# A change to a kernel

A Trainium2 kernel in raw Bass. Each change is traced through the code before it is run; then its result is given, and at the end why.

## The inputs

The reference program's inputs, by name, type and shape:

~~~text
x: float32 [2, 1024, 256]
ctx_1024: float32 [2, 154, 256]
mask_BxS2_bf1: bool [2, 154]
mask_Bx1xSxS2_if1: int32 [2, 1, 1024, 154]
L0_attn_W_DKV: float32 [256, 64]
L0_attn_W_UK: float32 [64, 256]
L0_attn_W_UV: float32 [64, 256]
L0_attn_W_UQ: float32 [256, 256]
L0_attn_W_O: float32 [256, 256]
L0_xattn_gm: float32 [256]
L0_xattn_bm: float32 [256]
L0_xattn_gl: float32 [256]
L0_xattn_bl: float32 [256]
L0_xattn_Wq: float32 [256, 1024]
L0_xattn_Wk: float32 [256, 1024]
L0_xattn_Wv: float32 [256, 1024]
L0_xattn_Wo: float32 [1024, 256]
L0_ffn_router_w: float32 [256, 8]
L0_ffn_router_b: float32 [8]
L0_ffn_expert_w: float32 [8, 256, 256]
L0_ffn_expert_b: float32 [8, 256]
L1_attn_Wqkv: float32 [768, 256]
L1_attn_bqkv: float32 [768]
L1_attn_Wproj: float32 [256, 256]
L1_attn_bproj: float32 [256]
L1_xattn_Wq: float32 [256, 256]
L1_xattn_bq: float32 [256]
L1_xattn_Wk: float32 [256, 256]
L1_xattn_bk: float32 [256]
L1_xattn_Wv: float32 [256, 256]
L1_xattn_bv: float32 [256]
L1_xattn_Wo: float32 [256, 256]
L1_xattn_bo: float32 [256]
L1_ffn_w_gate: int32 [768, 256]
L1_ffn_w_up: int32 [768, 256]
L1_ffn_w_down: int32 [256, 768]
L2_attn_in_proj_w: float32 [256, 1024]
L2_attn_conv_w: float32 [512, 4]
L2_attn_conv_b: float32 [512]
L2_attn_x_proj_w: float32 [512, 48]
L2_attn_dt_proj_w: float32 [16, 512]
L2_attn_dt_proj_b: float32 [512]
L2_attn_A_log: float32 [512, 16]
L2_attn_D: float32 [512]
L2_attn_out_proj_w: float32 [512, 256]
L2_attn_ln_g: float32 [256]
L2_attn_ln_b: float32 [256]
L2_attn_ff_w1: float32 [256, 1024]
L2_attn_ff_b1: float32 [1024]
L2_attn_ff_w2: float32 [1024, 256]
L2_attn_ff_b2: float32 [256]
L2_xattn_w_sim: float32 [768]
L2_xattn_b_sim: float32 [1]
L2_xattn_W_qv: float32 [1024, 256]
L2_xattn_b_qv: float32 [256]
L2_ffn_ln1_w: float32 [256]
L2_ffn_ln2_w: float32 [256]
L2_ffn_wq: float32 [256, 256]
L2_ffn_wk: float32 [256, 256]
L2_ffn_wv: float32 [256, 256]
L2_ffn_wo: float32 [256, 256]
L2_ffn_gate_w: float32 [8, 256]
L2_ffn_w1: float32 [8, 512, 256]
L2_ffn_w2: float32 [8, 256, 512]
L2_ffn_w3: float32 [8, 512, 256]
L3_attn_W_DQ: float32 [128, 16]
L3_attn_W_UQ: float32 [16, 128]
L3_attn_W_DKV: float32 [256, 16]
L3_attn_W_UKV: float32 [32, 256]
L3_attn_W_QR: float32 [64, 16]
L3_attn_W_KR: float32 [64, 16]
L3_attn_W_O: float32 [16, 16]
L3_attn_q_norm_w: float32 [16]
L3_attn_k_norm_w: float32 [16]
L3_xattn_Wq: float32 [256, 256]
L3_xattn_Wk: float32 [256, 256]
L3_xattn_Wv: float32 [256, 256]
L3_xattn_Wo: float32 [256, 256]
L3_xattn_bo: float32 [256]
L3_ffn_wq: float32 [256, 256]
L3_ffn_bq: float32 [256]
L3_ffn_wk: float32 [256, 256]
L3_ffn_bk: float32 [256]
L3_ffn_wv: float32 [256, 256]
L3_ffn_bv: float32 [256]
L3_ffn_wo: float32 [256, 256]
L3_ffn_bo: float32 [256]
L3_ffn_ln1_g: float32 [256]
L3_ffn_ln1_b: float32 [256]
L3_ffn_ln2_g: float32 [256]
L3_ffn_ln2_b: float32 [256]
L3_ffn_wr: float32 [256, 8]
L3_ffn_w1: float32 [8, 256, 1024]
L3_ffn_b1: float32 [8, 1024]
L3_ffn_w2: float32 [8, 1024, 256]
L3_ffn_b2: float32 [8, 256]
~~~

## The kernel

This version passes the check below. Parts that the changes do not touch are left out, as marked.

~~~python
from contextlib import ExitStack
import numpy as np
import concourse.bass as bass
from concourse import mybir
F32 = mybir.dt.float32
BF16 = mybir.dt.bfloat16
I32 = mybir.dt.int32
U8 = mybir.dt.uint8
F32R = mybir.dt.float32r
ALU = mybir.AluOpType
ACT = mybir.ActivationFunctionType
AX = mybir.AxisListType
NEG = -1e30
S = 1024
NT = 16
KC = 154
D = 256
# ... lines 18 to 30 left out
    def then_inc(self, mark, key):
        if self.inst is None:
            assert key not in mark.at, key
            mark.n += mark.unit
            mark.at[key] = mark.n
        else:
            self.inst.then_inc(mark.sem, mark.unit)
# ... lines 38 to 40 left out
    def wait_ge(self, mark, key):
        if self.real is not None and self.past.get(id(mark), 0) < mark.at[key]:
            self.past[id(mark)] = mark.at[key]
            self.real.wait_ge(mark.sem, mark.at[key])
# ... lines 45 to 52 left out
    def matmul(self, *a, **k):
        return Step(self.real and self.real.matmul(*a, **k))
    def transpose(self, *a, **k):
        return Step(self.real and self.real.transpose(*a, **k))
    def activation(self, *a, **k):
        return Step(self.real and self.real.activation(*a, **k))
    def tensor_tensor(self, *a, **k):
        return Step(self.real and self.real.tensor_tensor(*a, **k))
# ... lines 61 to 89 left out
    def take(self, dims, dt=F32, p0=0, p1=128):
        n = int(np.prod(dims))
        off = self.at
        self.at += n if dt in (F32, I32, F32R) else (n + 1) // 2
        assert self.at <= self.hi, (self.at, self.hi)
        return self.view(off, dims, dt, p0, p1)
    def clear(self):
        self.at = self.lo
class Kernel:
    def __init__(self, nc, ctx, ins, out):
# ... lines 100 to 103 left out
        with nc.sbuf_tensor("SC", [128, TOT - LOW], F32) as SC:
            self.SC = SC
        with nc.sbuf_tensor("QB", [128, QBW], F32R) as QB:
# ... lines 107 to 109 left out
        self.PS = ctx.enter_context(nc.psum_tensor("PS", [128, 8, 512], F32))
        self.split_scratch = False
        self.mm = Mark(ctx.enter_context(nc.semaphore("s_pe_results")))
        self.av = Mark(ctx.enter_context(nc.semaphore("s_act_results")))
        self.vv = Mark(ctx.enter_context(nc.semaphore("s_dve_results")))
# ... lines 115 to 120 left out
        self.scr = Heap(self.view, LOW, TOT)
        take = self.fixed.take
        self.X = take([NT, D])
        self.XNT = take([2, 2048])
# ... lines 125 to 136 left out
        dram = lambda name, rows: nc.dram_tensor(name, (rows, D), F32, kind="Internal").ap()
# ... lines 138 to 171 left out
    def __init__(self, K, heap, name, dt=F32):
# ... lines 173 to 182 left out
class Norm(Stage):
    def __init__(self, K, tag, steps, mul=None, add=None, heap=None, weights=None):
        self.K, self.tag, self.steps, self.mul, self.add, self.weights = K, tag, steps, mul, add, weights
# ... lines 186 to 189 left out
        for kind, _, _, _ in steps:
# ... lines 191 to 193 left out
            else:
                self.st.append((None, heap.take([NT]), heap.take([NT]), heap.take([NT])))
                self.sq.append(heap.take([2, D]))
# ... lines 197 to 207 left out
    def root(self, e, r, g):
        vv, av, tag = self.K.vv, self.K.av, self.tag
        kind, src, _, eps = self.steps[r]
        st, mv, sd, rs = self.st[r]
        s_ = slice(4 * g, 4 * g + 4)
        if kind == "rms":
            e.wait_ge(av, (tag, r, "ms", 4 * g + 3))
            e.tensor_scalar(sd[:, s_], mv[:, s_], 1.0 / D, eps, ALU.mult, ALU.add).then_inc(vv, (tag, r, "var", g))
# ... lines 216 to 224 left out
    def scale(self, e, r, g):
        vv, tag = self.K.vv, self.tag
        kind, src, dst, _ = self.steps[r]
# ... lines 228 to 232 left out
        for i in range(4 * g, 4 * g + 4):
            if kind == "ln":
                m = e.tensor_scalar(dst[:, i, :], src[:, i, :], mv[:, i, 0:1], rs[:, i:i + 1], ALU.subtract, ALU.mult)
# ... lines 236 to 238 left out
    def tick_dve(self, e, t):
        for r, (kind, _, _, _) in enumerate(self.steps):
# ... lines 241 to 254 left out
        K, tag = self.K, self.tag
# ... lines 256 to 262 left out
        K, tag, sd = self.K, self.tag, self.st[r][2]
        e.wait_ge(K.vv, (tag, r, "var", g))
        e.activation(sd[:, 4 * g:4 * g + 4], sd[:, 4 * g:4 * g + 4], ACT.Sqrt).then_inc(K.av, (tag, r, "sd", g))
    def tick_act(self, e, t):
        for r, (kind, _, _, _) in enumerate(self.steps):
# ... lines 268 to 274 left out
    def act_turned(self, e, k):
        K, tag = self.K, self.tag
        if self.weights is not None:
            e.wait_ge(self.weights.ready, "all")
        for c in range(2):
            e.wait_ge(K.mm, (tag, "turn", k, c))
            dst, src = K.XNT[:, c, 512 * k:512 * k + 512], K.PS[:, 2 * k + c, :]
# ... lines 282 to 299 left out
        K, tag = self.K, self.tag
# ... lines 301 to 314 left out
class Project(Stage):
    next = None
    def __init__(self, K, tag, O, wo, dst):
        self.K, self.tag, self.O, self.wo, self.dst = K, tag, O, wo, dst
# ... lines 319 to 321 left out
    def pe(self, e):
        K, tag = self.K, self.tag
# ... lines 324 to 332 left out
        for k in range(4):
# ... lines 334 to 336 left out
            for g in range(2):
                if k >= 2:
                    e.wait_ge(K.vv, (tag, "sum", k - 2, g))
                for z in range(2):
                    i = 4 * k + 2 * g + z
                    for c in range(2):
                        t = e.matmul(K.PS[:, 4 + 2 * (k % 2) + g, 256 * z:256 * z + 256], K.XNT[:, c, 128 * i:128 * i + 128], self.wo(c),
# ... lines 344 to 350 left out
    def act(self, e):
        K, tag = self.K, self.tag
        for k in range(4):
            for c in range(2):
                e.wait_ge(K.mm, (tag, "turn", k, c))
                e.activation(K.XNT[:, c, 512 * k:512 * k + 512], K.PS[:, (2 * k + c) % 4, :], ACT.Copy).then_inc(K.av, (tag, "T", k, c))
# ... lines 357 to 361 left out
        K, tag = self.K, self.tag
# ... lines 363 to 374 left out
class AddBias(Stage):
    def __init__(self, K, tag, dst, bias, ready=None):
        self.K, self.tag, self.dst, self.bias, self.ready = K, tag, dst, bias, ready
    def pool(self, e):
        if self.ready is not None:
            e.wait_ge(self.ready, "all")
        for k in range(4):
            v = self.dst[:, 4 * k:4 * k + 4, :]
            e.tensor_tensor(v, v, bc(self.bias.unsqueeze(1), [128, 4, D]), ALU.add).then_inc(self.K.gv, (self.tag, k))
# ... lines 384 to 386 left out
        self.K, self.name = K, name
# ... lines 388 to 408 left out
        K.last.done = K.tail.done
    return norm
class Attention(Stage):
    has_post = False
    lead = 0.3
    def __init__(self, K, tag, KV, causal):
        self.K, self.tag, self.KV, self.causal = K, tag, KV, causal
        scr = K.scr
# ... lines 417 to 423 left out
        self.O = scr.take([NT, D])
# ... lines 425 to 438 left out
    def place(self):
# ... lines 440 to 462 left out
        for at, _, p in line:
# ... lines 464 to 466 left out
        for pieces in self.slots:
            order += pieces
# ... lines 469 to 476 left out
    def spread(self, pieces, a, b, rank=0):
        n = len(pieces)
        return [(a + (b - a) * k / n, rank, p) for k, p in enumerate(pieces)]
    def prep(self, s):
        splits = [("split", s, w) for w in range(len(self.work))]
        turns = [[("turn", s, w, z) for z in range(2) if self.work[w][2 + z]] for w in range(len(self.work))]
        pieces = splits[0:2]
        for k in range(len(self.work)):
            pieces += splits[k + 2:k + 3] + turns[k]
        return pieces
# ... lines 487 to 492 left out
    def bank(self, p):
        return 5 + self.use[p] % 3
# ... lines 495 to 497 left out
        K, tag = self.K, self.tag
# ... lines 499 to 528 left out
    def qkv(self, e, s, w, ps):
        K = self.K
# ... lines 531 to 536 left out
        else:
            src, lo, hi = (lambda c: K.XNT[:, c, r0:r0 + 128]), 0, 384 if hk else 128
# ... lines 539 to 542 left out
        K, tag, PS = self.K, self.tag, self.K.PS
# ... lines 544 to 594 left out
        _, u, i, half = p
# ... lines 596 to 604 left out
        K, tag, PS = self.K, self.tag, self.K.PS
# ... lines 606 to 626 left out
        K, tag = self.K, self.tag
# ... lines 628 to 652 left out
        K, tag, PS = self.K, self.tag, self.K.PS
# ... lines 654 to 702 left out
        _, s, w, z = p
# ... lines 704 to 711 left out
    def act(self, e):
        K, tag, PS = self.K, self.tag, self.K.PS
# ... lines 714 to 716 left out
        for n, (u, t) in enumerate(self.steps):
# ... lines 718 to 731 left out
        K, tag = self.K, self.tag
# ... lines 733 to 737 left out
        K, tag = self.K, self.tag
        _, s, w = p
# ... lines 740 to 750 left out
    def dve_piece(self, e, p):
        K, tag, PS = self.K, self.tag, self.K.PS
        if p[0] == "split":
# ... lines 754 to 763 left out
            if not self.hi_on_pool(s):
                e.wait_ge(K.av, (tag, "hi", s, w))
                e.tensor_tensor(a[0:rows, lo:hi], a[0:rows, lo:hi], ST[0:rows, lo:hi, :, 0:16], ALU.subtract).then_inc(K.vv, (tag, "rest", s, w))
# ... lines 767 to 778 left out
        elif p[0] == "fin1":
# ... lines 780 to 791 left out
            e.tensor_tensor(Mst[:, :, :, 1], self.nm, Mst[:, :, :, 0], ALU.subtract).then_inc(K.vv, (tag, "fin1", u))
# ... lines 793 to 810 left out
    def dve(self, e):
# ... lines 812 to 814 left out
        for pieces in self.slots:
            for p in pieces:
                self.dve_piece(e, p)
        self.dve_piece(e, ("out", len(self.units) - 1))
    def fill(self, e):
        K, tag = self.K, self.tag
        zero = self.vE + self.ST + self.Mst
        for k, v in enumerate(zero):
            e.memset(v, 0.0).then_inc(K.gv, (tag, "zero", k))
        full, part = self.KV // 128, self.KV % 128
        if part:
            for k, v in enumerate(self.P):
                e.memset(v, 0.0).then_inc(K.gv, (tag, "zero P", k))
        e.wait_ge(K.gv, (tag, "zero", len(zero) - 1))
        for k, v in enumerate(self.vh):
            e.memset(v[:, 0:full, :, 16:17], 1.0).then_inc(K.gv, (tag, "one", k))
            if part:
                e.memset(v[0:part, full, :, 16:17], 1.0).then_inc(K.gv, (tag, "one part", k))
        for k, v in enumerate(self.ST):
            e.memset(v[:, 1, :, QH:QM], 1.0).then_inc(K.gv, (tag, "one k", k) if k < 2 else (tag, "filled"))
    def pool_piece(self, e, p):
        K, tag = self.K, self.tag
        if p[0] != "split":
            return
        _, s, w = p
# ... lines 840 to 843 left out
        if self.hi_on_pool(s):
# ... lines 845 to 853 left out
            e.tensor_tensor(a[0:rows, lo:hi], a[0:rows, lo:hi], ST[0:rows, lo:hi, :, 0:16], ALU.subtract).then_inc(K.gv, (tag, "rest", s, w))
# ... lines 855 to 861 left out
        if hq:
            e.wait_ge(K.gv, (tag, "mid q", s, w))
            m = e.tensor_tensor(self.slot(ST, rows, 0, [5]), a[0:rows, 0], self.slot(ST, rows, 0, [3]), ALU.subtract)
            m.then_inc(K.gv, (tag, "lo q" if hk else "parts", s, w))
        if hk:
            e.wait_ge(K.gv, (tag, "mid k", s, w))
            e.tensor_tensor(self.slot(ST, rows, 1, [2]), a[0:rows, 1], self.slot(ST, rows, 1, [1]), ALU.subtract).then_inc(K.gv, (tag, "parts", s, w))
    def pool(self, e):
        for p in self.first:
            self.pool_piece(e, p)
        for pieces in self.slots:
            for p in pieces:
# ... lines 874 to 904 left out
        self.K = K
        self.c, self.x, self.t = K.load("d_const"), K.load("d_x"), K.load("d_ctx")
    def sp(self, e):
        K = self.K
# ... lines 909 to 914 left out
        K = self.K
# ... lines 916 to 932 left out
class LatentAttention(Attention):
# ... lines 934 to 937 left out
    def qkv(self, e, s, w, ps):
        b, hh = s // 2, s % 2
        r0 = b * S + 128 * self.work[w][0]
        for c in range(2):
            e.matmul(ps[:, 0:128], self.K.XNT[:, c, r0:r0 + 128], self.uq[:, c, 128 * hh:128 * hh + 128], start=c == 0, stop=c == 1)
        t0, p = r0 - b * S, slice(64 * b, 64 * b + 64)
        return e.matmul(ps[:, 128:384], self.ckv[p, t0:t0 + 128], self.ukv[p, hh, :], start=True, stop=True)
class Latent(Stage):
    def __init__(self, K, tag, dkv, ckv):
        self.K, self.tag, self.dkv, self.ckv = K, tag, dkv, ckv
    def pe(self, e):
        K = self.K
        for k in range(4):
            for c in range(2):
                t = e.matmul(K.PS[0:64, k, :], self.dkv[:, c, :], K.XNT[:, c, 512 * k:512 * k + 512], start=c == 0, stop=c == 1)
            t.then_inc(K.mm, (self.tag, k))
    def act(self, e):
        K = self.K
# ... lines 956 to 959 left out
        K = self.K
# ... lines 961 to 968 left out
    K.tail = Project(K, "o0", att.O, rows_of(w.to[:, 1152:1664]), K.X)
# ... lines 970 to 972 left out
class Router:
    def __init__(self, K, tag):
        self.K, self.tag = K, tag
        take = K.scr.take
        self.l = take([NT, 8])
        self.mx, self.p, self.s, self.r = take([NT]), take([NT, 8]), take([NT]), take([NT])
    def pe_logits(self, e, wr, bias, norm=None):
        K = self.K
        for i in range(NT):
# ... lines 982 to 984 left out
            for c in range(2):
                t = e.matmul(o, K.XNT[:, c, 128 * i:128 * i + 128], wr(c), start=c == 0, stop=c == 1 and bias is None)
# ... lines 987 to 990 left out
        K = self.K
# ... lines 992 to 994 left out
    def dve_softmax(self, e):
        K, vv, tag = self.K, self.K.vv, self.tag
        e.tensor_reduce(self.mx, self.l, AX.X, ALU.max).then_inc(vv, (tag, "lmax"))
        e.wait_ge(vv, (tag, "lmax"))
        e.tensor_tensor(self.p, self.l, bc(self.mx.unsqueeze(2), [128, NT, 8]), ALU.subtract).then_inc(vv, (tag, "l-max"))
# ... lines 1000 to 1010 left out
        vv, key = self.K.vv, lambda k: (self.tag, what, k)
# ... lines 1012 to 1028 left out
        K, st = self.K, self.stage
# ... lines 1030 to 1035 left out
        for k in range(1, 4):
            self.act_turned(e, k)
    def dve(self, e):
        e.memset(self.stage.wide, 0.0).then_inc(self.K.vv, "2 pad 0")
        super().dve(e)
class TopOne(Stage):
    next = None
    def __init__(self, K):
        self.K, self.w = K, K.W[2]
        self.done = (K.vv, ("2 sum", 4 * NT - 1, 1))
        w = self.w.to
# ... lines 1047 to 1052 stand in the diff
        take = K.scr.take
        self.mx, self.sc, self.oh = take([NT]), take([NT, 8]), take([NT, 8])
        self.G = take([NT, 8])
        self.GT = take([2, 4, 128])
        self.wide, self.lt, self.bb, self.one = take([2, 32]), take([512]), take([8]), take([1])
        self.norm = EarlyLogits(K, "n2", [layer(K.X, take([NT, D]))], self)
    def bank(self, n):
        return 2 + n % 6
    def sums(self, e, g):
        e.wait_ge(self.K.vv, ("2 sum", 16 * g + 15, 1))
        e.wait_ge(self.K.vv, ("2 bias", g, 1))
    def sp(self, e):
        e.dma_start(self.eb, self.K.ins["pk2e"]).then_inc(self.eb_ready, "all")
    def pe_logits(self, e, g):
        K = self.K
# ... lines 1068 to 1070 left out
        for c in range(2):
            t = e.matmul(K.PS[32 * g:32 * g + 32, 0, :], self.wide[:, c, :], K.XNT[:, c, 512 * g:512 * g + 512], start=c == 0, stop=c == 1,
# ... lines 1073 to 1075 left out
        K = self.K
# ... lines 1077 to 1085 left out
        K = self.K
# ... lines 1087 to 1096 left out
    def pe(self, e):
        K, PS = self.K, self.K.PS
# ... lines 1099 to 1102 left out
        e.wait_ge(self.w.ready, "all")
        e.matmul(PS[:, 2, 0:8], K.ones[0:1, 0:128], self.rb, start=True, stop=True).then_inc(K.mm, "2 bb")
        self.pe_logits(e, 3)
        e.wait_ge(K.av, "2 lt")
        for j in range(4):
            t = e.transpose(PS[:, 1, 128 * j:128 * j + 128], self.lt[:, 128 * j:128 * j + 128], K.ident)
        t.then_inc(K.mm, "2 logits")
        for i in range(NT):
            for e2 in range(4):
                n = 4 * i + e2
                if n >= 6:
# ... lines 1114 to 1122 stand in the diff
            if i % 4 == 2:
                self.pe_bias(e, i // 4)
        if self.next is not None:
            for k in range(4):
                if k == 0:
                    e.wait_ge(K.vv, ("2 bias", 3, 1))
                else:
                    last = max(n for n in range(4 * NT) if self.bank(n) == 2 * k + 1)
                    e.wait_ge(K.vv, ("2 sum", last, 1))
                    last = max(n for n in range(4 * NT) if self.bank(n) == 2 * k)
                    e.wait_ge(K.vv, ("2 sum", last, 1))
                self.next.pe_turn(e, k)
    def act(self, e):
        K = self.K
        e.wait_ge(K.mm, "2 bb")
        e.activation(self.bb, K.PS[:, 2, 0:8], ACT.Copy).then_inc(K.av, "2 bb")
        for g in range(4):
            e.wait_ge(K.mm, ("2 by expert", g))
# ... lines 1141 to 1146 stand in the diff
                e.wait_ge(K.mm, ("2 bias", k - 2, 1))
            e.activation(self.GT[0:8, k % 2], K.PS[0:8, 0, :].rearrange("p (j n) -> p j n", j=4), ACT.Copy).then_inc(K.av, ("2 GT", k))
            if self.next is not None:
                self.next.tick_act(e, k)
        if self.next is not None:
            for k in range(4):
                self.next.act_turned(e, k)
    def dve_bias(self, e, k):
        K = self.K
        for j2 in range(2):
# ... lines 1157 to 1159 left out
    def dve(self, e):
        K, X, G, PS = self.K, self.K.X, self.G, self.K.PS
# ... lines 1162 to 1171 left out
        for i in range(NT):
            if i % 4 == 3:
                e.wait_ge(K.vv, ("2 sum", 4 * i - 1, 1))
                self.dve_bias(e, i // 4)
                e.wait_ge(K.vv, ("2 bias", i // 4, 1))
            for e2 in range(4):
                n = 4 * i + e2
                e.wait_ge(K.mm, ("2 experts", n))
                for k in range(2):
                    if e2 > 0 or k > 0:
# ... lines 1182 to 1187 stand in the diff
            for k in range(4, 4 + self.next.lag):
                self.next.tick_dve(e, k)
def stages_2(K):
    st = TopOne(K)
    K.tail = st
    return [st.norm, st]
class BatchAttention(Stage):
    def __init__(self, K):
        self.K, self.w = K, K.W[3]
        w = self.w.to
        self.wqkv = w[:, 0:1536].rearrange("p (c n) -> p c n", c=2)
        self.wo = rows_of(w[:, 1536:2048])
        take = K.scr.take
# ... lines 1201 to 1203 left out
        self.pr = [take([2, 2, D]) for _ in range(2)]
# ... lines 1205 to 1207 left out
        self.O = take([NT, D])
    def sp(self, e):
        e.dma_start(self.rows, self.K.ins["pk3r"]).then_inc(self.rows_ready, "all")
    def pe(self, e):
        K, PS = self.K, self.K.PS
        e.wait_ge(self.w.ready, "all")
        for i in range(8):
            for b in range(2):
                for z in range(2):
# ... lines 1217 to 1220 left out
                    for c in range(2):
                        t = e.matmul(PS[:, bank, 0:hi - lo], K.XNT[:, c, b * S + 128 * i:b * S + 128 * i + 128], self.wqkv[:, c, lo:hi],
# ... lines 1223 to 1228 left out
    def dve(self, e):
        K, PS, vv = self.K, self.K.PS, self.K.vv
        e.wait_ge(self.rows_ready, "all")
        for i in range(8):
# ... lines 1233 to 1250 left out
            e.tensor_tensor(sc, sc, bc(mx.unsqueeze(2), [128, 2, 2, 16]), ALU.subtract).then_inc(vv, ("3 s-max", i))
# ... lines 1252 to 1261 left out
            e.wait_ge(vv, ("3 pv", i, 1))
            e.wait_ge(K.gv, ("3 pv", i, 1))
            for r in range(2):
                e.tensor_tensor(self.O[:, 8 * r + i, :], pr[:, r, 0], pr[:, r, 1], ALU.add).then_inc(vv, ("3 o", i, r))
    def pool(self, e):
        K = self.K
        for i in range(8):
            x = i % 2
            V = self.qk[x][:, :, 512:768]
            e.wait_ge(K.vv, ("3 p", i))
            for c in range(2):
# ... lines 1273 to 1278 stand in the diff
    return [norm, Meet(K, "n3"), AddBias(K, "bias3", K.X, st.rows[:, 768:1024], st.rows_ready), st,
            Meet(K, "a3"), K.tail]
class Row(Stage):
    def __init__(self, K, name, n, heap=None):
        self.to, self.src, self.ready = (heap or K.scr).take([n]), K.ins[name], K.load(f"d_{name}")
    def sp(self, e):
        e.dma_start(self.to, self.src).then_inc(self.ready, "all")
def stages_4(K):
    w = K.W[4]
    row = Row(K, "pk4r", 1024)
# ... lines 1289 to 1291 left out
    norm = follow(K, Norm(K, "n4", [layer(K.X, K.view(LOW + 1024, [NT, D]))]))
    K.tail = Project(K, "o4", att.O, rows_of(w.to[:, 1536:2048]), K.X)
    K.early = Early()
# ... lines 1295 to 1306 left out
class NormParts(Norm):
# ... lines 1308 to 1312 left out
        K, tag = self.K, self.tag
# ... lines 1314 to 1316 left out
    def dve_turned(self, e):
        K, tag = self.K, self.tag
        for k in range(4):
            for c in range(2):
                s_ = slice(512 * k, 512 * k + 512)
                e.wait_ge(K.av, (tag, "hi", k, c))
                e.tensor_tensor(self.lo[:, c, s_], K.PS[:, 2 * k + c, :], self.hi[:, c, s_].bitcast(F32), ALU.subtract).then_inc(K.vv, (tag, "lo", k, c))
class Whole(Stage):
    def __init__(self, K, w):
        self.K, self.w, self.to = K, w, K.view(w.at, [w.n], F32R)
    def dve(self, e):
        e.wait_ge(self.w.ready, "all")
        for k in (0, 2):
            s_ = slice(1536 * k, 1536 * k + 1536)
            e.tensor_copy(self.to[:, s_], self.w.to[:, s_]).then_inc(self.K.vv, ("whole", k))
    def act(self, e):
        s_ = slice(1536, 3072)
        e.wait_ge(self.w.ready, "all")
        e.activation(self.to[:, s_], self.w.to[:, s_], ACT.Copy).then_inc(self.K.av, ("whole", 1))
class Swiglu(Stage):
# ... lines 1337 to 1339 left out
        self.K, self.tag, self.nf, self.norm, self.wg, self.wu, self.wd = K, tag, nf, norm, wg, wu, wd
        take = K.scr.take
# ... lines 1342 to 1347 left out
    def pe(self, e):
        K, tag, PS, nf, x = self.K, self.tag, self.K.PS, self.nf, self.norm
# ... lines 1350 to 1364 left out
        e.wait_ge(K.vv, ("whole", 2))
        e.wait_ge(K.av, ("whole", 1))
        for k in range(4):
            e.wait_ge(K.vv, (x.tag, "lo", k, 1))
            for f in range(nf):
# ... lines 1370 to 1373 left out
                for z, w in ((0, self.wg), (1, self.wu)):
                    if n >= 2:
                        e.wait_ge(K.av, (tag, "silu", n - 2)) if z == 0 else e.wait_ge(K.vv, (tag, "h", n - 2))
                    for c in range(2):
                        for p, part in enumerate((x.hi, x.lo)):
                            t = e.matmul(PS[:, 2 * y + z, :], w(f, c), part[:, c, 512 * k:512 * k + 512], start=c + p == 0, stop=c + p == 2)
# ... lines 1380 to 1386 left out
    def act(self, e):
        K, tag, nf = self.K, self.tag, self.nf
        def high(n):
# ... lines 1390 to 1394 left out
        for n in range(4 * nf):
# ... lines 1396 to 1400 left out
            if n > 0:
                high(n - 1)
        high(4 * nf - 1)
        if self.next is not None:
            self.next.act_all(e)
    def dve(self, e):
        K, tag, X, nf = self.K, self.tag, self.K.X, self.nf
# ... lines 1408 to 1413 left out
        def low(n):
            k, f = divmod(n, nf)
            e.wait_ge(K.av, (tag, "hi", n))
            e.tensor_tensor(self.h[k % 2][1][:, f, :], self.full[n % 2], self.h[k % 2][0][:, f, :].bitcast(F32), ALU.subtract).then_inc(K.vv, (tag, "lo", k, f))
        for n in range(4 * nf):
# ... lines 1419 to 1425 left out
            if n > 0:
                low(n - 1)
# ... lines 1428 to 1431 left out
        low(4 * nf - 1)
# ... lines 1433 to 1439 left out
def stages_5(K):
    w = K.W[5]
    whole = Whole(K, w)
    wg = whole.to[:, 0:1536].rearrange("p (c n) -> p c n", c=2)
    wu = whole.to[:, 1536:3072].rearrange("p (c n) -> p c n", c=2)
    wd = whole.to[:, 3072:4608].rearrange("p (f n) -> p f n", f=6)
    take = K.scr.take
    h = [[take([6, 512], F32R) for _ in range(2)] for _ in range(2)]
    norm = NormParts(K, "n5", K.X, K.view(K.scr.at + 8352, [NT, D]))
    take([160 + NT * D])
    follow(K, norm)
    if K.early is not None:
        K.early.list.append(whole)
        whole = Early()
    K.tail = Swiglu(K, "ffn5", 6, norm, h, lambda f, c: wg[:, c, 128 * f:128 * f + 128], lambda f, c: wu[:, c, 128 * f:128 * f + 128], lambda f: wd[:, f, :])
    return [whole, norm, K.tail]
class CrossNorm(Stage):
    def __init__(self, K, big):
        self.K, self.big = K, big
        self.ct = K.view(big.ct_at, [4, D])
        take = K.scr.take
# ... lines 1461 to 1464 left out
        K, g = self.K, self.big
# ... lines 1466 to 1475 left out
    def dve(self, e):
        K, g, ct = self.K, self.big, self.ct
# ... lines 1478 to 1494 left out
        for i in range(4):
            e.tensor_scalar(ct[:, i, :], ct[:, i, :], self.mv[:, i, 0:1], self.rs[:, i:i + 1], ALU.subtract, ALU.mult).then_inc(K.vv, ("1 ctx xn", i))
    def pe(self, e):
        K = self.K
# ... lines 1499 to 1506 left out
        self.K, self.big = K, big
        self.ct, self.mk8, self.ready = ctx.ct, ctx.mk8, ctx.ready
    def sp(self, e):
        K, ctx = self.K, self.K.ins["ctx"]
# ... lines 1511 to 1516 left out
        K, g = self.K, self.big
# ... lines 1518 to 1535 left out
class BigCross(Stage):
# ... lines 1537 to 1540 left out
    def __init__(self, K):
        self.K = K
# ... lines 1543 to 1550 left out
        for y in range(3):
            for z, n in ((0, S), (1, S + KC)):
                for part in (self.hi, self.lo):
                    part[z].append(K.RR[:, at:at + n])
                    at += n
        take = K.scr.take
# ... lines 1557 to 1603 left out
        self.banks, self.before = {}, {}
# ... lines 1605 to 1638 left out
        K = self.K
# ... lines 1640 to 1646 left out
    def bank(self, p):
        return self.K.PS[:, self.banks[p][0], :]
# ... lines 1649 to 1654 left out
    def pe_piece(self, e, p):
        K, PS = self.K, self.K.PS
# ... lines 1657 to 1659 left out
        if p[0] == "proj":
# ... lines 1661 to 1663 left out
            for c in range(2):
                src = K.XNT[:, c, b * S + at:b * S + at + n] if at < S else self.fT[:, c, KC * b:KC * b + KC]
                m = e.matmul(self.bank(p)[:, 0:n], (self.wk if z else self.wq)[:, c, 128 * j:128 * j + 128], src, start=c == 0, stop=c == 1)
            m.then_inc(K.mm, p)
        elif p[0] == "v":
            _, pr, i = p
            b, j = pr // 8, pr % 8
            for t in range(4 * i, min(4 * i + 4, 10)):
                n = self.rows[t]
                for c in range(2):
                    src = K.XNT[:, c, b * S + 128 * t:b * S + 128 * t + 128] if t < 8 else self.fT[:, c, KC * b + 128 * (t - 8):KC * b + 128 * (t - 8) + n]
# ... lines 1675 to 1696 left out
    def wait_high(self, e, pr, i):
        e.wait_ge(self.K.av, ("1 high", pr, i))
    def pe_max(self, e, p):
        K, PS = self.K, self.K.PS
        _, pr, i = p
        Q, Kh = self.hi[0][pr % 3], self.hi[1][pr % 3]
        halves = (slice(0, 64), slice(64, 128))
        if i < 16:
# ... lines 1705 to 1707 left out
            for j, r in enumerate(halves):
                m = e.matmul(PS[:, 5 + j, :], Q[r, 128 * qt:128 * qt + 128], Kh[r, 512 * k:512 * k + 512], start=True, stop=True)
        else:
            self.wait_high(e, pr, 3)
            for x, qt in enumerate(self.context[i - 16]):
                self.wait_high(e, pr, 0 if qt < 4 else 4)
                for j, r in enumerate(halves):
                    e.matmul(PS[:, 5 + j, KC * x:KC * x + KC], Q[r, 128 * qt:128 * qt + 128], Kh[r, S:S + KC], start=True, stop=False)
                for j, r in enumerate(halves):
                    m = e.matmul(PS[:, 5 + j, KC * x:KC * x + KC], self.mQ[r, :], self.aK[pr // 8][r, S:S + KC], start=False, stop=True)
        m.then_inc(K.mm, p)
    def pe_scores(self, e, pr, d, z):
        K, PS = self.K, self.K.PS
# ... lines 1721 to 1726 left out
        for x, (k, q) in enumerate(terms):
            for j, r in enumerate((slice(0, 64), slice(64, 128))):
# ... lines 1729 to 1731 left out
        K = self.K
# ... lines 1733 to 1748 left out
        K = self.K
# ... lines 1750 to 1769 left out
    def act_piece(self, e, p):
        K = self.K
        if p is None:
            return
        if p[0] == "proj":
# ... lines 1775 to 1778 left out
            e.activation(self.hi[z][pr % 3][:, at:at + n], self.bank(p)[:, 0:n], ACT.Copy).then_inc(K.av, ("1 high", pr, i))
# ... lines 1780 to 1807 left out
        K, PS = self.K, self.K.PS
# ... lines 1809 to 1823 left out
    def dve_piece(self, e, p):
        K, PS, X = self.K, self.K.PS, self.K.X
        if p is None:
            return
        if p[0] == "proj":
# ... lines 1829 to 1831 left out
            e.wait_ge(K.av, ("1 high", pr, i))
            e.tensor_tensor(self.lo[z][pr % 3][:, at:at + n], self.bank(p)[:, 0:n], self.hi[z][pr % 3][:, at:at + n].bitcast(F32),
                            ALU.subtract).then_inc(K.vv, p)
# ... lines 1835 to 1844 left out
        elif p[0] == "fin1":
# ... lines 1846 to 1856 left out
            e.tensor_tensor(self.Mst[:, :, 1:128:64], nm, self.Mst[:, :, 0:128:64], ALU.subtract).then_inc(K.vv, p)
# ... lines 1858 to 1865 left out
        K = self.K
# ... lines 1867 to 1880 left out
        K = self.K
# ... lines 1882 to 1885 left out
        K = self.K
# ... lines 1887 to 1919 left out
        K = self.K
# ... lines 1921 to 1933 left out
def stages_1(K):
    K.split_scratch = True
    K.scr.at = LOW + RRW
# ... lines 1937 to 1939 left out
    K.scr.at = big.xn_at
    xn = K.scr.take([NT, D])
    K.scr.at = end
    norm = follow(K, Norm(K, "n1", [layer(K.X, xn), layer(xn, xn)], mul=lambda c: big.g[:, 0, c:c + 1], add=lambda c: big.g[:, 1, c:c + 1], weights=K.W[1][0]))
    K.split_scratch = False
    both = ("pe", "act", "dve", "pool")
    return [Wait(K.W[1][0].ready, both), Wait(K.W[1][1].ready, both), BigRows(K, big, ctx), norm, Meet(K, "n1"), ctx, Meet(K, "ctx1"), big]
class Mamba(Stage):
    passes = 4
    def __init__(self, K):
        self.K = K
# ... lines 1951 to 1963 left out
        take = K.scr.take
        self.ud, self.du = [take([4, S]) for _ in range(2)], take([4, S])
        self.MO = take([NT, D])
# ... lines 1967 to 1987 left out
        self.flip = Norm(K, "6 flip", [layer(K.X, K.view(self.da_at, [NT, D]))], heap=Heap(K.view, dg_at, dg_at + 1024))
# ... lines 1989 to 1997 left out
    def pe_xz(self, e, sq, chunk, half, bank):
        K, b = self.K, sq % 2
        for c in range(2):
            t = e.matmul(K.PS[:, bank, :], self.inp[:, c, 128 * chunk:128 * chunk + 128],
                         K.XNT[:, c, b * S + 512 * half:b * S + 512 * half + 512], start=c == 0, stop=c == 1)
        return t
    def pe_xp(self, e, sq, c):
        K = self.K
# ... lines 2006 to 2015 left out
        K, PS = self.K, self.K.PS
# ... lines 2017 to 2025 left out
        K = self.K
# ... lines 2027 to 2037 left out
        K = self.K
# ... lines 2039 to 2046 left out
        K = self.K
# ... lines 2048 to 2055 left out
        K = self.K
# ... lines 2057 to 2064 left out
        K = self.K
# ... lines 2066 to 2081 left out
        K = self.K
# ... lines 2083 to 2096 left out
        K = self.K
# ... lines 2098 to 2113 left out
        K, PS = self.K, self.K.PS
# ... lines 2115 to 2137 left out
        K = self.K
# ... lines 2139 to 2206 left out
        K, x = self.K, c % 2
# ... lines 2208 to 2215 left out
        K, u = self.K, self.u(sq)
# ... lines 2217 to 2219 left out
        K = self.K
# ... lines 2221 to 2224 left out
        K = self.K
# ... lines 2226 to 2231 left out
        K = self.K
# ... lines 2233 to 2235 left out
        K = self.K
# ... lines 2237 to 2245 left out
        K = self.K
# ... lines 2247 to 2250 left out
        K = self.K
# ... lines 2252 to 2260 left out
        K = self.K
# ... lines 2262 to 2270 left out
        K = self.K
# ... lines 2272 to 2280 left out
        K = self.K
# ... lines 2282 to 2286 left out
        K = self.K
# ... lines 2288 to 2293 left out
    def act_flip(self, e):
        K = self.K
# ... lines 2296 to 2299 left out
        for k in range(4):
            for c in range(2):
                e.wait_ge(K.mm, ("6 z", 1, 1, 3))
                e.wait_ge(K.mm, ("6 flip", "turn", k, c))
                e.activation(K.XNT[:, c, 512 * k:512 * k + 512], K.PS[:, 4 + (2 * k + c) % 4, :], ACT.Copy).then_inc(K.av, ("6 flip", "T", k, c))
    def act(self, e):
        K = self.K
# ... lines 2307 to 2369 left out
        K = self.K
# ... lines 2371 to 2375 left out
        K, cw = self.K, self.cw
# ... lines 2377 to 2384 left out
    def dve_parts(self, e, sq):
        K, bcs, rbc, mid = self.K, self.bcs, self.rbc, self.mid
        for half in range(2):
# ... lines 2388 to 2394 left out
            e.tensor_tensor(rbc[0:32, 0:512], src, bcs[0:32, s_], ALU.subtract).then_inc(K.vv, ("6 b rest", sq, half))
# ... lines 2396 to 2399 left out
            e.tensor_tensor(bcs[64:96, s_], rbc[0:32, 0:512], mid[0:32, 0:512], ALU.subtract).then_inc(K.vv, ("6 bcs", sq, half))
    def dve_max(self, e, sq, half):
        K = self.K
# ... lines 2403 to 2407 left out
        K = self.K
# ... lines 2409 to 2413 left out
        K, s_ = self.K, self.half(half)
# ... lines 2415 to 2420 left out
        K, s_ = self.K, self.half(half)
# ... lines 2422 to 2426 left out
        K = self.K
# ... lines 2428 to 2433 left out
        K = self.K
# ... lines 2435 to 2450 left out
        K = self.K
        bank = K.PS[:, 4 + (4 * k + c) % 3, :]
# ... lines 2453 to 2455 left out
        K = self.K
# ... lines 2457 to 2464 left out
        K = self.K
# ... lines 2466 to 2478 left out
        K = self.K
# ... lines 2480 to 2527 left out
        K = self.K
# ... lines 2529 to 2537 left out
class Gelu(Stage):
# ... lines 2539 to 2541 left out
        self.K, self.tag, self.nf, self.w1, self.w2, self.b1 = K, tag, nf, w1, w2, b1
# ... lines 2543 to 2545 left out
    def pe(self, e):
        K, tag, PS, nf = self.K, self.tag, self.K.PS, self.nf
# ... lines 2548 to 2559 left out
        for k in range(4):
            for f in range(nf):
# ... lines 2562 to 2564 left out
                for c in range(2):
                    t = e.matmul(PS[:, n % 4, :], self.w1(f, c), K.XNT[:, c, 512 * k:512 * k + 512], start=c == 0, stop=c == 1)
# ... lines 2567 to 2574 left out
        K, tag, nf = self.K, self.tag, self.nf
# ... lines 2576 to 2584 left out
        K, tag, X = self.K, self.tag, self.K.X
# ... lines 2586 to 2597 left out
def stages_6(K):
    w, wb = K.W[6]
    at = K.scr.at
    first = follow(K, Norm(K, "n6", [layer(K.X, K.view(LOW + 27000, [NT, D]))], heap=Heap(K.view, LOW + 31100, LOW + 31400)))
    m = Mamba(K)
    K.scr.at = at
    xn = K.scr.take([NT, D])
# ... lines 2605 to 2607 left out
    K.tail = ffn
# ... lines 2609 to 2611 left out
class Fused(Stage):
    def __init__(self, K):
        self.K = K
# ... lines 2615 to 2618 left out
        take = K.scr.take
        self.row = take([260])
        self.ct = take([4, D])
        self.ready = K.load("d_p7")
        self.HQ = take([NT, D])
        self.hqT = take([2, 2048])
        self.prod = take([2, 2048])
        self.XN = take([NT, D])
# ... lines 2627 to 2633 left out
        self.w4 = take([2, 2, D])
    def turn_bank(self, n):
        return (0, 1, 2, 3, 4, 7, 5, 6)[n]
    def pe(self, e):
# ... lines 2638 to 2642 left out
        def scores(i):
# ... lines 2644 to 2646 left out
            for c in range(2):
                e.matmul(PS[:, i % 3, 0:KC], K.XNT[:, c, 128 * i:128 * i + 128], self.d3[:, c, KC * b:KC * b + KC], start=c == 0, stop=False)
# ... lines 2649 to 2716 left out
    def dve(self, e):
# ... lines 2718 to 2740 left out
        def product(k):
            s_ = slice(512 * k, 512 * k + 512)
            e.wait_ge(K.av, ("7 hqT", k, 1))
            e.tensor_tensor(self.prod[:, 1, s_], K.XNT[:, 1, s_], self.hqT[:, 1, s_], ALU.mult).then_inc(vv, ("7 prod", k))
# ... lines 2745 to 2759 left out
    def pool(self, e):
# ... lines 2761 to 2763 left out
        for k in range(4):
            s_ = slice(512 * k, 512 * k + 512)
            e.wait_ge(K.av, ("7 hqT", k, 0))
            e.tensor_tensor(self.prod[:, 0, s_], K.XNT[:, 0, s_], self.hqT[:, 0, s_], ALU.mult).then_inc(K.gv, ("7 prod", k))
# ... lines 2768 to 2782 left out
class FusedOut(Stage):
# ... lines 2784 to 2792 left out
    def pe(self, e):
        K, f, PS = self.K, self.f, self.K.PS
        e.wait_ge(K.av, ("7 hqT", 3, 1))
        for n in range(8):
# ... lines 2797 to 2800 left out
            for z in range(2):
                i = 2 * n + z
                for c in range(6):
                    lhs = (K.XNT, f.hqT, f.prod)[c // 2][:, c % 2, 128 * i:128 * i + 128]
# ... lines 2805 to 2867 left out
class Slots:
    far = 100000.0
    def __init__(self, K, tag, tiles, bank, room, there, back):
# ... lines 2871 to 2873 left out
        self.a, self.b, self.whole = take([2, NT]), take([2, NT]), take([NT], I32)
# ... lines 2875 to 2896 left out
    def dve_hot(self, e, z, slot, known):
# ... lines 2898 to 2901 left out
        e.tensor_copy(self.whole, slot).then_inc(vv, (tag, "whole", z))
        e.wait_ge(vv, (tag, "whole", z))
        e.tensor_scalar(self.whole, self.whole, 127, None, ALU.bitwise_and).then_inc(vv, (tag, "low bits", z))
        e.wait_ge(vv, (tag, "low bits", z))
        e.tensor_copy(b, self.whole).then_inc(vv, (tag, "b", z))
        e.wait_ge(vv, (tag, "b", z))
        e.tensor_tensor(a, slot, b, ALU.subtract).then_inc(vv, (tag, "a", z))
# ... lines 2909 to 2975 left out
class TopTwo(Stage):
    blocks = 23
    next = None
    def __init__(self, K, H, norm, yz, room):
# ... lines 2980 to 2999 left out
        self.XE = [take([2, D]) for _ in range(2)]
        self.XT = [take([2, 256]) for _ in range(2)]
        self.Y = [take([2, D]) for _ in range(2)]
# ... lines 3003 to 3117 left out
    def dve(self, e):
# ... lines 3119 to 3136 left out
        e.tensor_tensor(self.beg, self.end, self.tiles_, ALU.subtract).then_inc(vv, "8 beg")
# ... lines 3138 to 3146 left out
        for z, oh in enumerate((self.oh1, self.oh2)):
# ... lines 3148 to 3160 left out
        e.tensor_tensor(m2, m2, m1, ALU.subtract).then_inc(vv, "8 m2-m1")
# ... lines 3162 to 3186 left out
def stages_8(K):
    w = K.W[8]
    K.WA.clear()
    H = K.WA.take([NT, D])
# ... lines 3191 to 3198 left out
    yz = K.scr.take([NT, 2, D])
    xn = K.view(LOW, [NT, D])
    norm = Norm(K, "n8b", [rms(H, xn, 1e-5)], mul=lambda c: l2[:, c:c + 1])
    norm.carried(project)
    moe = TopTwo(K, H, norm, yz, Heap(K.view, LOW + NT * D, LOW + 2 * NT * D))
# ... lines 3204 to 3207 left out
class ShortAttention(Attention):
# ... lines 3209 to 3216 left out
    def qkv(self, e, s, w, ps):
        r0 = (s // 2) * S + 128 * self.work[w][0]
        return e.matmul(ps[:, 0:512], self.K.XNT[:, s % 2, r0:r0 + 128], self.flat[:, 0:512], start=True, stop=True)
# ... lines 3220 to 3231 left out
class Ranks(Stage):
# ... lines 3233 to 3236 left out
    def pe(self, e):
# ... lines 3238 to 3245 left out
        for i in range(NT):
# ... lines 3247 to 3249 left out
            for hh in range(2):
                t = e.matmul(PS[:, 2 + x, 256 * hh:256 * hh + 256], K.XNT[:, hh, 128 * i:128 * i + 128], a.flat[:, 0:256], start=True, stop=True)
# ... lines 3252 to 3277 left out
class ShortOut(Stage):
# ... lines 3279 to 3284 left out
    def pe(self, e):
# ... lines 3286 to 3292 left out
        for n in range(8):
            for z in range(2):
                i = 2 * n + z
                for c in range(2):
                    t = e.matmul(PS[:, n, 256 * z + 128 * c:256 * z + 128 * c + 128], K.XNT[:, c, 128 * i:128 * i + 128], a.flat[:, 512:640],
# ... lines 3298 to 3302 left out
    def act(self, e):
        K = self.K
        for k in range(4):
            for c in range(2):
                e.wait_ge(K.mm, ("9 OT", k, c))
                e.activation(K.XNT[:, c, 512 * k:512 * k + 512], K.PS[:, 2 * k + c, :], ACT.Copy).then_inc(K.av, ("9 OT", k, c))
# ... lines 3309 to 3321 left out
def stages_9(K):
# ... lines 3323 to 3329 left out
    att.sm, att.BD, att.RQ, att.flat = sm, BD, RQ, BD.rearrange("p z h d -> p (z h d)")
# ... lines 3331 to 3346 left out
class Masks(Stage):
    def __init__(self, K, b1, an, mq, mT):
        self.K, self.b1, self.an, self.mq, self.mT = K, b1, an, mq, mT
    def dve(self, e):
# ... lines 3351 to 3355 left out
        e.tensor_scalar(b1, b1, 1.0, -NEG, ALU.subtract, ALU.mult).then_inc(vv, "10 add")
# ... lines 3357 to 3377 left out
def stages_10(K):
# ... lines 3379 to 3386 left out
    norm = follow(K, Norm(K, "n10", [layer(K.X, K.view(at, [NT, D]))]))
# ... lines 3388 to 3394 left out
class Capacity(Stage):
    def __init__(self, K, H, norm, slots, yz, ring, zeroed):
# ... lines 3397 to 3411 left out
        self.XE = [take([4, D]) for _ in range(2)]
        self.Y = [take([4, D]) for _ in range(2)]
# ... lines 3414 to 3464 left out
    def pe(self, e):
# ... lines 3466 to 3492 left out
        for x in range(8):
# ... lines 3494 to 3496 left out
            for f in range(8):
# ... lines 3498 to 3500 left out
                for c in range(2):
                    t = e.matmul(PS[:, f % 4, :], w1[:, c, 128 * f:128 * f + 128], K.XNT[:, c, 512 * (x % 4):512 * (x % 4) + 512], start=c == 0, stop=c == 1)
# ... lines 3503 to 3518 left out
    def dve(self, e):
# ... lines 3520 to 3531 left out
        for z, oh in enumerate((self.oh1, self.oh2)):
# ... lines 3533 to 3565 left out
        for z, oh in enumerate((self.oh1, self.oh2)):
# ... lines 3567 to 3572 left out
        def turned(x):
            for c in range(2):
# ... lines 3575 to 3577 left out
                e.tensor_scalar(K.XNT[:, c, 512 * (x % 4):512 * (x % 4) + 512], PS[:, 6 + c, :], self.lw[:, 2, c:c + 1], self.lw[:, 3, c:c + 1],
                                ALU.mult, ALU.add).then_inc(vv, ("11 XT", x, c))
        def summed(x):
            b2 = self.ring[x % 2][:, 4104:4360]
            e.wait_ge(self.w2_ready[x % 2], x)
            for i2 in range(2):
# ... lines 3584 to 3586 left out
                e.tensor_tensor(self.Y[x % 2][:, 2 * i2:2 * i2 + 2, :], PS[:, 4 + i2, :].rearrange("p (k c) -> p k c", k=2),
                                bc(b2.unsqueeze(1), [128, 2, D]), ALU.add).then_inc(vv, ("11 Y", x, i2))
# ... lines 3589 to 3610 left out
def stages_11(K):
    w = K.W[11]
    K.WA.clear()
    H = K.WA.take([NT, D])
# ... lines 3615 to 3624 left out
    yz = K.scr.take([NT, 2, D])
    xn = K.view(LOW + 8720, [NT, D])
    slots = Slots(K, "s11", 32, 5, Heap(K.view, LOW + 8720 + NT * D, LOW + 8720 + 2 * NT * D), K.xg, K.yg)
# ... lines 3628 to 3631 left out
    first = follow(K, Norm(K, "n11", [layer(K.X, H), layer(H, K.view(LOW, [NT, D]))], mul=lambda c: lw[:, 0, c:c + 1],
# ... lines 3633 to 3783 left out
def layout(I):
# ... lines 3785 to 3810 left out
    o["pk6"] = cat(ch(a["in_proj_w"]), ch(np.concatenate([a["x_proj_w"][:, 0:16], np.zeros((512, 16), np.float32), a["x_proj_w"][:, 16:48]], 1)), ch(a["out_proj_w"]), ch(a["ff_w1"]), pad_rows(a["dt_proj_w"]), ch(a["conv_w"]),
                   cols(a["conv_b"]), cols(a["dt_proj_b"]), ch(a["A_log"]), cols(a["D"]), cols(a["ln_g"]), cols(a["ln_b"]), cols(a["ff_b1"]),
# ... lines 3813 to 3845 left out
~~~

## The check

Each version is built for the chip and then run in the instruction-level simulator with its race detector on. The run must end, and the outputs must be finite and agree with the reference within bounds. A version can fail by a data race, a semaphore race, a deadlock, NaN or inf, wrong values, a read of memory that it has not written, or a refusal by the build. The simulator fills memory that was never written with NaN and refuses most reads of bytes that still belong to an earlier tile.

## Change 1, to the kernel above

~~~diff
--- before.py
+++ after.py
@@ -1047,6 +1047,11 @@
         self.ew = w[:, 0:4096].rearrange("p (c e n) -> p c e n", c=2, e=8)
         self.rw = w[:, 4096:4112].rearrange("p (c n) -> p c n", c=2)
         self.rb = w[0:1, 4112:4120]
+        self.wh, self.wl = [K.scr.take([2, 8, D], F32R) for _ in range(2)]
+        self.xh, self.xl = [K.scr.take([2, 3, 512], F32R) for _ in range(2)]
+        flat = lambda v, c, k: v[:, c].rearrange("p e n -> p (e n)")[:, 512 * k:512 * k + 512]
+        self.pieces = [tuple(flat(v, c, k) for v in (self.ew, self.wh, self.wl)) for c in range(2) for k in range(4)]
+        self.pieces += [(K.XNT[:, c, 512 * k + 512:512 * k + 1024], self.xh[:, c, k], self.xl[:, c, k]) for k in range(3) for c in range(2)]
         self.eb = K.scr.take([D], F32, 0, 8)
         self.eb_ready = K.load("d_eb")
         self.router = Router(K, "r2")
@@ -1114,9 +1119,18 @@
                     e.wait_ge(K.vv, ("2 sum", n - 6, 1))
                 elif n == 0:
                     e.wait_ge(K.av, "2 bb")
-                for c in range(2):
-                    t = e.matmul(PS[:, self.bank(n), :], K.XNT[:, c, 128 * i:128 * i + 128],
-                                 self.ew[:, c, 2 * e2:2 * e2 + 2, :].rearrange("p e n -> p (e n)"), start=c == 0, stop=c == 1)
+                pair = lambda v, c: v[:, c, 2 * e2:2 * e2 + 2, :].rearrange("p e n -> p (e n)")
+                if i < 4:
+                    for c in range(2):
+                        t = e.matmul(PS[:, self.bank(n), :], K.XNT[:, c, 128 * i:128 * i + 128], pair(self.ew, c), start=c == 0, stop=c == 1)
+                else:
+                    if e2 == 0 and i % 4 == 0:
+                        e.wait_ge(K.vv, ("2 low", 7 + 2 * (i // 4)))
+                    part = lambda v, c: v[:, c, i // 4 - 1, 128 * (i % 4):128 * (i % 4) + 128]
+                    for c in range(2):
+                        e.matmul(PS[:, self.bank(n), :], part(self.xh, c), pair(self.wh, c), start=c == 0, stop=False)
+                        e.matmul(PS[:, self.bank(n), :], part(self.xh, c), pair(self.wl, c), start=False, stop=False)
+                        t = e.matmul(PS[:, self.bank(n), :], part(self.xl, c), pair(self.wh, c), start=False, stop=c == 1)
                 t.then_inc(K.mm, ("2 experts", n))
             if i % 4 == 1:
                 self.pe_gates(e, i // 4)
@@ -1141,6 +1155,8 @@
         e.activation(self.lt, K.PS[:, 0, :], ACT.Copy).then_inc(K.av, "2 lt")
         e.activation(self.one, K.ones[:, 0:1], ACT.Exp).then_inc(K.av, "2 table")
         self.router.act_softmax(e)
+        for m, (whole, high, _) in enumerate(self.pieces):
+            e.activation(high, whole, ACT.Copy).then_inc(K.av, ("2 high", m))
         for k in range(4):
             e.wait_ge(K.mm, ("2 GT", k))
             if k >= 2:
@@ -1182,6 +1198,10 @@
                         e.wait_ge(K.vv, ("2 sum", n, 0) if k else ("2 sum", n - 1, 1))
                     e.scalar_tensor_tensor(out=X[:, i, :], in0=PS[:, self.bank(n), 256 * k:256 * k + 256], scalar=G[:, i, 2 * e2 + k:2 * e2 + k + 1],
                                            in1=X[:, i, :], op0=ALU.mult, op1=ALU.add).then_inc(K.vv, ("2 sum", n, k))
+                if 1 <= n <= len(self.pieces):
+                    whole, high, low = self.pieces[n - 1]
+                    e.wait_ge(K.av, ("2 high", n - 1))
+                    e.tensor_tensor(low, whole, high.bitcast(F32), ALU.subtract).then_inc(K.vv, ("2 low", n - 1))
             if self.next is not None and i % 4 == 3:
                 self.next.tick_dve(e, i // 4)
         if self.next is not None:
@@ -1273,6 +1293,7 @@
                 e.tensor_tensor(self.pr[x][:, 1, c].rearrange("p (h d) -> p h d", d=16), V[:, c].rearrange("p (h d) -> p h d", d=16),
                                 bc(self.ex[x][:, 1, c].unsqueeze(2), [128, 16, 16]), ALU.mult).then_inc(K.gv, ("3 pv", i, c))
 def stages_3(K):
+    K.scr.take([16800])
     st = BatchAttention(K)
     norm = follow(K, Norm(K, "n3", [layer(K.X, st.O)]))
     K.tail = Project(K, "o3", st.O, st.wo, K.X)
~~~

### Trace

1. Hunks in order.
   - Hunk 1 takes `wh`, `wl` ([2, 8, 256], F32R), `xh`, `xl` ([2, 3, 512], F32R) from `K.scr` ahead of `eb`, and builds `self.pieces`.
   - Hunk 2 keeps the old matmul for `i < 4`. For `i >= 4` it waits on `("2 low", …)` and runs six F32R matmuls into `bank(n)`.
   - Hunk 3 adds ACT copies, each incrementing `K.av` under `("2 high", m)`.
   - Hunk 4 adds DVE subtractions, each incrementing `K.vv` under `("2 low", n - 1)`.
   - Hunk 5 takes 16800 words at the start of stage 3's scratch.

2. Indices of `pieces`. The weights give c in 0..1 and k in 0..3. `flat` turns [8, 256] into 2048 columns, and k = 3 ends at 2048, so indices 0..7 cover all of `ew`. For XNT, index 8 + 2k + c covers columns 512k+512 to 512k+1024, and k = 2 ends at 2048. There are 14 pieces. Every operand is [128, 512], and `xh[:, c, k]` matches.

3. Does PE wait for the right piece? At i = 4 it waits on 7 + 2·1 = 9, so pieces 8 and 9 (tokens 512..1023) and all weights are done. At i = 8 it waits on 11, and at i = 12 on 13, the last key. `part` uses block i // 4 - 1 = 0, 1, 2 and column 128·(i % 4), the same token as the old `128 * i`. Within each group, i % 4 = 1..3 follow on the same queue with the same block. Key 9 on `K.vv` comes after keys 0..8 from the same DVE stream, so one wait covers the weights.

4. Are all keys produced? DVE runs the added block for 1 <= n <= 14, so low 0 follows the sums of n = 1, low 9 those of n = 10, and low 13 those of n = 14. ACT makes 14 high keys. No key is missing or doubled.

5. Can the new waits close a cycle? PE at n = 16 needs low 9, which needs DVE past n = 10. That needs `("2 experts", 10)`, from the `i < 4` branch, which waits for no low key. At n = 32, low 11 needs only n = 12. DVE waits on high m, which ACT emits after `act_softmax` and before its first `("2 GT", 0)` wait. The copies contain no wait of their own. `pe_bias` at i = 2 may need GT 0, hence the copies first, but the copies need nothing from it. No cycle appears in printed lines; the bodies of `pe_gates` and `pe_bias` are left out.

6. Who writes the sources before ACT reads? `ew` arrives by DMA. ACT waits for `"2 bb"`, which PE increments after `e.wait_ge(self.w.ready, "all")`, so the load is ordered. XNT is written by ACT in `act_turned`, and issue order alone would not make the read safe. However, `act` waits on `("2 by expert", g)` for all four g, and group 3's matmul in `pe_logits(e, 3)` reads XNT columns 1536..2047. The three lines before that matmul are left out; if they hold the wait on the turned copies that the matmul needs for itself, ACT is ordered after its own writes through PE. The other groups are read alike.

7. Who writes `high` before DVE reads it? `e.wait_ge(K.av, ("2 high", n - 1))` stands directly before the subtraction. PE's reads of `xh` and `wh` are ordered through that wait followed by the `K.vv` increment. `low` is waited on directly. The next stage's overwrite of XNT waits for its turn matmuls, which wait on late `("2 sum", …)` keys; DVE emitted low 13 before those, and PE issued its XNT reads before the turns.

8. Legality. Both matmul operands are F32R for `i >= 4` and both F32 for `i < 4`; they are not mixed. The output is 512 fp32, one bank. `start` is true only for c = 0's first matmul and `stop` only for the last, so each group clears its bank once, as the Trainium skill's page on PSUM requires. Banks 2..7 are still guarded by the `n - 6` wait that precedes the new code. DVE's inputs both start at partition 0, hence in one quadrant, and neither is in PSUM. `high.bitcast(F32)` is the form that `NormParts` uses.

9. Values. With a = ah + al and w = wh + wl, the matmuls sum ah·wh + ah·wl + al·wh for each c. Only al·wl is missing, a product of two rounding remainders. Router logits still use the full XNT through `pe_logits`, so the choice of expert does not move.

10. Space in stage 2. The new tiles take 2·4096 + 2·3072 = 14336 words. Then `eb` ends at 14592, the router at 14896, `G` at 15296, `GT` at 16320, `wide` at 16384, `lt` at 16896, `bb` at 16904, `one` at 16905, and the norm target at 21001, if the heap starts empty. `stages_6` names scratch up to `LOW + 31400`, so this fits if that span is inside the heap.

11. Does stage 3 overlap live stage 2 tiles? Its norm writes `st.O` during `tick_dve`. `O` comes after the two `pr` tiles of 1024 words, so it is at least 16800 + 2048 = 18848. That lies above `G`, `GT` and every new tile; the dead n2 target can lie there. The first words from 16800 overlap the end of `lt`, plus `bb` and `one`, all used before the expert loop ends. The gate of the `rows` DMA is left out; with the base 2464 words further past the start of `eb` than before, it overlaps none of `G`, `GT` and the new tiles.

12. Size of stage 3: 16800 plus rows 1024, `qk` about 3072, `pr` 2048, `O` 4096 and small tiles is about 27500 words. The total cannot be formed exactly, but it is below 31400.

13. Do stage 4's early writes meet the moved `st.O`? The n4 target is `LOW + 1024` to `LOW + 5120`, away from it. n4's statistics and the Pool memsets in `fill` lie at offsets set by left-out takes. They could reach the moved `O` while `o3` still reads it. The printed lines neither show this nor exclude it.

14. Similarly, `"2 pad 0"` now writes near LOW + 16320 instead of LOW + 1984, over another part of the preceding stage's scratch. DVE reaches it after its own last work there; the tiles at that place are not printed.

15. Weighing. No certain fault was found. The riskiest new access is PE's read of `xh`, `xl`, `wh` and `wl`, closed by `e.wait_ge(K.vv, ("2 low", 7 + 2 * (i // 4)))`. The remaining doubt is a data race from the moved scratch of stages 2 and 3, with lack of space behind it. The forecast is that the version passes.

Verdict before the run: it passes the check (chance of passing: 67 in 100).

### Result

The version passed the check. It also gave the right result on a Trainium2 chip.

## Why change 1 passed

A near version failed with a data race:

~~~text
RaceCondition: Single-core race (core 0)
WRITE(SC) without proper synchronization with prior op READ(QB) which is PE instruction #7786, but this WRITE is only synchronized with PE instructions through #7757.
Prior Instruction I-9748 :  PE Matmult out=[dt.float32@PS_set+1024:[[4096, 128], [1, 512]]] in=[dt.float32r@QB_set+6144:[[20480, 128], [1, 512]], dt.float32r@QB_set+10368:[[20480, 128], [1, 128]]] start_tensor_calc=False stop_tensor_calc=False tile_size=(128, 128) tile_position=(0, 0) 
[cut]
~~~

From that version to this one:

~~~diff
--- before.py
+++ after.py
@@ -1294,4 +1294,5 @@
                                 bc(self.ex[x][:, 1, c].unsqueeze(2), [128, 16, 16]), ALU.mult).then_inc(K.gv, ("3 pv", i, c))
 def stages_3(K):
+    K.scr.take([16800])
     st = BatchAttention(K)
     norm = follow(K, Norm(K, "n3", [layer(K.X, st.O)]))
~~~

The weak place is stage 3's scratch. `K.scr.take([16800])` moves `BatchAttention`'s tiles above the operands that stage 2's PE still reads. `wh`, `wl`, `xh` and `xl` take 14336 words; with `G` and `GT` the live tiles end at 16320, below 16800. `O` therefore starts at 18848 or later, clear of them all, when n3's ticks run inside the expert loop.

The near version lacks only that line. Its message names a read of QB at 6144 and 10368. With the heap at offset 0, 6144 is `wl`, c = 1, e2 = 0, and 10368 is `xh`, c = 1, i = 9. That is n = 36, bank 2 (PS+1024).

The write is ordered only through #7757, 29 PE instructions before #7786. Four groups of six matmuls and five of n = 36 make 29, so, if the numbers count no waits, #7757 is the last matmul of n = 31. The writer is cut off; it is likely n3's tick after i = 7, `self.next.tick_dve(e, i // 4)`.

The rule comes from the message: a write to reused bytes must be synchronised with the earlier read. SC and QB share bytes by the message; the printed `with nc.sbuf_tensor("SC", ...)` block ends before the one for QB begins, so QB can take the bytes that SC gave back.

The trace in hindsight. Step 11 decided it: `O` lies above "every new tile", though step 15 named the "2 low" wait as the riskiest access instead.

Step 11's "all used before the expert loop ends" is not shown: the reads of `bb` are not printed; the gate of the first write to those words is left out too. Step 7's "which wait on late `("2 sum", …)` keys" is false for k = 0, which waits on `("2 bias", 3, 1)`; that still follows low 13.

Step 6 rests on left-out lines, and step 12's 27500 on unseen small tiles (the sizes it names sum to 27040, and the takes of `rows` and `qk` are left out too). Step 10's "if the heap starts empty" is borne out by the message's offsets. The pass settles the doubts in steps 13 and 14 for the check's schedule.

To carry over. When a stage gains scratch tiles that are read until late in its loop, compare their end with the start of the tiles that the next stage's interleaved ticks write, and check that the offset between the two covers it.
